# Routing comparison rebuilt as one rotated logit matmul with pairwise verdicts, with the constants, row order and semaphores around it

A Trainium2 kernel in raw Bass, reviewed for correctness before it was run.

## The reference

~~~python
import numpy as np
import jax
import jax.numpy as jnp
def _softmax(x, axis=-1):
    return jax.nn.softmax(x, axis=axis)
def _gelu(x):
    return jax.nn.gelu(x, approximate=True)
def _silu(x):
    return jax.nn.silu(x)
def _sigmoid(x):
    return jax.nn.sigmoid(x)
def _layernorm(x, axis=-1, eps=1e-05):
    m = jnp.mean(x, axis=axis, keepdims=True)
    v = jnp.var(x, axis=axis, keepdims=True)
    return (x - m) / jnp.sqrt(v + eps)
def _scatter_add(tgt, idx, src, axis=0):
    return tgt.at[idx].add(src)
def _segment_sum(src, seg, n):
    return jax.ops.segment_sum(src, seg, n)
kernel_name = 'mk_adaln_ffn_d1_seqx_r2_2e9d1d'
def setup_inputs(seed: int=0):
    np.random.seed(seed)
    _w = jnp.asarray
    def _rec_inputs():
        import jax
        import jax.numpy as jnp
        _rk = jax.random.key(seed)
        x = -0.000125 + 0.9999 * jax.random.normal(jax.random.fold_in(_rk, 1), (8, 512, 2048), jnp.float32)
        _lenS = 512 - jax.random.randint(jax.random.fold_in(_rk, 7), (8,), 0, max(1, 512 // 4) + 1, jnp.int32)
        _lenS2 = 512 - jax.random.randint(jax.random.fold_in(_rk, 8), (8,), 0, max(1, 512 // 4) + 1, jnp.int32)
        itok_B_0_23 = jax.random.randint(jax.random.fold_in(_rk, 11), (8,), 0, 24, jnp.int32)
        return (x, itok_B_0_23)
    x, itok_B_0_23 = _rec_inputs()
    def _L0_cond_setup():
        import jax, jax.numpy as jnp
        import numpy as np
        R = 16
        ALPHA = 32
        SCALING = ALPHA / R
        SLOTS = 32
        IN_F = 2048
        OUT_F = 2048
        B, T = (8, 512)
        key = jax.random.key(seed)
        k1, k2, k3, k4, k5, k6 = jax.random.split(key, 6)
        x = jax.random.normal(k1, (B, T, IN_F), dtype=jnp.float32)
        adapter_mapping = jax.random.randint(k2, (B,), 0, SLOTS, dtype=jnp.int32)
        W = jax.random.normal(k3, (OUT_F, IN_F), dtype=jnp.float32) * 0.02
        b = jax.random.normal(k4, (OUT_F,), dtype=jnp.float32) * 0.02
        lora_As = jax.random.normal(k5, (SLOTS, IN_F, R), dtype=jnp.float32) * 0.02
        lora_Bs = jax.random.normal(k6, (SLOTS, R, OUT_F), dtype=jnp.float32) * 0.02
        return {'x': x, 'adapter_mapping': adapter_mapping, 'W': W, 'b': b, 'lora_As': lora_As, 'lora_Bs': lora_Bs}
    _L0_cond_all = _L0_cond_setup()
    _L0_cond_in = {k: v for k, v in _L0_cond_all.items() if k in ('W', 'b', 'lora_As', 'lora_Bs')}
    del _L0_cond_all
    def _L0_ffn_setup():
        import jax, jax.numpy as jnp
        import numpy as np
        R = 16
        LORA_ALPHA = 16
        SCALING = LORA_ALPHA / R
        key = jax.random.key(seed)
        kx, kr, ka = jax.random.split(key, 3)
        B, S, D, DO, E = (4, 1024, 2048, 2048, 8)
        x = jax.random.normal(kx, (B, S, D), dtype=jnp.float32)
        bound_r = 1.0 / np.sqrt(D)
        route_w = jax.random.uniform(kr, (E, D), jnp.float32, -bound_r, bound_r)
        bound_a = 1.0 / np.sqrt(D)
        A = jax.random.uniform(ka, (E, R, D), jnp.float32, -bound_a, bound_a)
        kb = jax.random.fold_in(key, 7)
        Bw = jax.random.normal(kb, (E, DO, R), dtype=jnp.float32) * 0.02
        return {'x': x, 'route_w': route_w, 'A': A, 'Bw': Bw}
    _L0_ffn_all = _L0_ffn_setup()
    _L0_ffn_in = {k: v for k, v in _L0_ffn_all.items() if k in ('route_w', 'A', 'Bw')}
    del _L0_ffn_all
    return {'x': x, 'itok_B_0_23': itok_B_0_23, 'L0_cond_W': _L0_cond_in['W'], 'L0_cond_b': _L0_cond_in['b'], 'L0_cond_lora_As': _L0_cond_in['lora_As'], 'L0_cond_lora_Bs': _L0_cond_in['lora_Bs'], 'L0_ffn_route_w': _L0_ffn_in['route_w'], 'L0_ffn_A': _L0_ffn_in['A'], 'L0_ffn_Bw': _L0_ffn_in['Bw']}
def reference(x, itok_B_0_23, L0_cond_W, L0_cond_b, L0_cond_lora_As, L0_cond_lora_Bs, L0_ffn_route_w, L0_ffn_A, L0_ffn_Bw):
    import jax
    import jax.numpy as jnp
    def _L0_cond_ref(x, adapter_mapping, W, b, lora_As, lora_Bs):
        import jax, jax.numpy as jnp
        import numpy as np
        R = 16
        ALPHA = 32
        SCALING = ALPHA / R
        SLOTS = 32
        IN_F = 2048
        OUT_F = 2048
        B, T = (8, 512)
        base_out = jnp.einsum('bti,oi->bto', x, W) + b
        A = lora_As[adapter_mapping]
        Bm = lora_Bs[adapter_mapping]
        lora_h = jnp.einsum('bti,bir->btr', x, A)
        lora_out = jnp.einsum('btr,bro->bto', lora_h, Bm)
        return base_out + lora_out * SCALING
    def _L0_ffn_ref(x, route_w, A, Bw):
        import jax, jax.numpy as jnp
        import numpy as np
        R = 16
        LORA_ALPHA = 16
        SCALING = LORA_ALPHA / R
        logits = jnp.einsum('bsd,ed->bse', x, route_w)
        topk_v, topk_idx = jax.lax.top_k(logits, 1)
        E = logits.shape[-1]
        route_weight = jax.nn.one_hot(topk_idx[..., 0], E, dtype=logits.dtype) * topk_v
        h = jnp.einsum('bsd,erd->bser', x, A)
        wh = route_weight[..., None] * h
        out = jnp.einsum('bser,eor->bso', wh, Bw) * SCALING
        return out
    x = x + _L0_ffn_ref(_L0_cond_ref(x, itok_B_0_23, L0_cond_W, L0_cond_b, L0_cond_lora_As, L0_cond_lora_Bs), L0_ffn_route_w, L0_ffn_A, L0_ffn_Bw)
    return x
_drawn_inputs = setup_inputs
def setup_inputs(seed=0):
    import zlib
    import numpy as np
    out = dict(_drawn_inputs(seed))
    spreads = {}
    factors = {'L0_cond_b': 8.0, 'L0_cond_lora_As': 4.418, 'L0_cond_lora_Bs': 4.377}
    for name, (base, spread) in spreads.items():
        noise = np.random.default_rng([zlib.crc32(name.encode()), seed]).standard_normal(out[name].shape)
        drawn = base * np.exp(spread * noise) if base else spread * noise
        out[name] = jnp.asarray(drawn.astype(out[name].dtype))
    for name, factor in factors.items():
        out[name] = (out[name] * factor).astype(out[name].dtype)
    return out
~~~

## The kernel before

This version passed the check below.

~~~python
from contextlib import ExitStack
import concourse.bass as bass
from concourse import mybir
ALU = mybir.AluOpType
ACT = mybir.ActivationFunctionType
AX_X = mybir.AxisListType.X
F32 = mybir.dt.float32
F32R = mybir.dt.float32r
I32 = mybir.dt.int32
P = 128
GROUP = 32
NGROUPS = P // GROUP
def adaln_ffn(nc, xT, slot_of, W, PT, bias, loraA, loraB, BwT, outT):
    NB, NQ, _, PC, T = xT.shape
    C = NQ * PC
    NP2 = C // 2
    NWB, NWH, _, WO, WI = W.shape
    E = 8
    R = 16
    ER = E * R
    PN = ER + E
    SCALING = 32 / R
    NSLOTS = loraA.shape[0]
    BIAS_ROW = E + R
    STACK = 3 * GROUP
    XRING = 12
    WRING = 8
    SRING = 4
    NWP = NWB * NWH
    PT_PARTS = [(0, 2), (2, 4), (4, 8), (8, 12), (12, 16)]
    NPT = len(PT_PARTS)
    OPEN = NWB // 2
    ORDER = [(blk, part) for part in range(NWH) for blk in range(OPEN)] + [
        (blk, part) for blk in range(OPEN, NWB) for part in range(NWH)]
    DONE = [max(n for n in range(NWP) if ORDER[n][0] == blk) + 1 for blk in range(NWB)]
    NPIECES = NB * NQ
    assert ER == P and WI == 2 * P and NWB == NP2 and NB * R == P and BIAS_ROW < GROUP
    ctx = ExitStack()
    with ctx:
        def sb(name, shape, dt=F32, scope=ctx):
            return scope.enter_context(nc.sbuf_tensor(name, shape, dt))
        def psum(name, shape):
            return ctx.enter_context(nc.psum_tensor(name, shape, F32))
        def sem(name):
            return ctx.enter_context(nc.semaphore(name))
        phase1 = ExitStack()
        w_ring = sb("w_ring", [P, WRING, WO, WI], F32, phase1)
        phase1.close()
        x_hi = sb("x_hi", [P, SRING, 2, T], F32R)
        x_lo = sb("x_lo", [P, SRING, 2, T], F32R)
        assert WRING == 2 * SRING and WO * WI == 2 * T
        x_ring = sb("x_ring", [P, XRING, PC, T])
        lb = x_ring[:, 8, :, :].rearrange("p c t -> p (c t)").rearrange("p (b c r) -> p b c r", b=NB, c=C)
        bw_raw = x_ring[:, 9, :, :].rearrange("p c t -> p (c t)")
        lb_cols = x_ring[:, 11, :, :].rearrange("p c t -> p (c t)").rearrange("p (c b r) -> p c b r", b=NB, c=C)
        EARLY = (8, 9, 11)
        phase1 = ExitStack()
        pt = sb("pt", [P, C, PN], F32, phase1)
        g_a = sb("g_a", [GROUP, NB, PN], F32, phase1)
        bp = sb("bp", [P, PN], F32, phase1)
        pb = sb("pb", [1, PN], F32, phase1)
        warm = sb("warm", [P, T], mybir.dt.bfloat16, phase1)
        ones = sb("ones", [P, 1], F32, phase1)
        beats0 = sb("beats0", [P, E, R], F32, phase1)
        phase1.close()
        e_top = sb("e_top", [2 * GROUP, T])
        e_two = sb("e_two", [2 * GROUP, T])
        e_odd = sb("e_odd", [GROUP, T])
        e_sum = sb("e_sum", [GROUP, T])
        wh_hi = [sb(f"wh_hi{i}", [P, T], F32R) for i in range(2)]
        wh_lo = [sb(f"wh_lo{i}", [P, T], F32R) for i in range(2)]
        wh = sb("wh", [P, T])
        assert C * PN + NB * PN + 2 * PN + P + 1 + T // 2 <= 9 * T, "the second lot covers the first"
        pb_sum = [sb(f"pb_sum{i}", [P, PN]) for i in range(2)]
        bias_sb = sb("bias_sb", [P, C])
        m_hi = sb("m_hi", [P, C, ER], F32R)
        m_lo = sb("m_lo", [P, C, ER], F32R)
        ext = [sb(f"ext{i}", [P, C, GROUP]) for i in range(2)]
        la = sb("la", [P, NB, C, R])
        bw_hi = sb("bw_hi", [P, C * P], F32R)
        bw_lo = sb("bw_lo", [P, C * P], F32R)
        g_st = sb("g_st", [STACK, NB, 3, ER], F32R)
        g_h, g_own, g_rival = g_a[:, :, E:PN], g_a[:, :, 0:E].unsqueeze(3).broadcast_to([GROUP, NB, E, R]), (
            g_a[:, :, 0:E].unsqueeze(2).broadcast_to([GROUP, NB, R, E]))
        G_PARTS = ((0, g_h, lambda ap: ap), (1, g_own, lambda ap: ap.rearrange("p b (e r) -> p b e r", e=E)),
                   (2, g_rival, lambda ap: ap.rearrange("p b (r e) -> p b r e", e=E)))
        e_bias = sb("e_bias", [2 * GROUP, 1])
        e_st = sb("e_st", [STACK, T], F32R)
        slots = sb("slots", [1, NB], I32)
        beats = sb("beats", [P, ER], F32R)
        all_beaten = sb("all_beaten", [P, 1])
        ahead = sb("ahead", [P, T], F32R)
        bank_e = psum("bank_e", [P, T])
        bank_h = psum("bank_h", [P, T])
        bank_r = psum("bank_r", [P, T])
        bank_l = psum("bank_l", [P, T])
        bank_out = [psum(f"bank_out{i}", [P, 2, T]) for i in range(2)]
        d_slots, d_bias, d_bw, d_lb, d_la0, d_la = (sem(n) for n in ("d_slots", "d_bias", "d_bw", "d_lb", "d_la0", "d_la"))
        d_pt = [sem(f"d_pt{i}") for i in range(NPT)]
        d_w_first = sem("d_w_first")
        d_w = [sem(f"d_w{i}") for i in range(WRING)]
        d_x = [sem(f"d_x{i}") for i in range(XRING)]
        d_out = [sem(f"d_out{i}") for i in range(XRING)]
        d_last = sem("d_last")
        d_g = sem("d_g")
        g_zero, g_const, g_lb, g_ext = sem("g_zero"), sem("g_const"), sem("g_lb"), sem("g_ext")
        t_pb, t_bp, t_w = (sem(n) for n in ("t_pb", "t_bp", "t_w"))
        t_ext, t_main, t_log, t_rival, t_stack, t_count, t_out = (
            sem(n) for n in ("t_ext", "t_main", "t_log", "t_rival", "t_stack", "t_count", "t_out"))
        a_beats, a_bp, a_ghi, a_bw, a_m = (sem(n) for n in ("a_beats", "a_bp", "a_ghi", "a_bw", "a_m"))
        a_xhi, a_top, a_odd, a_ehi, a_log, a_wh = (sem(n) for n in ("a_xhi", "a_top", "a_odd", "a_ehi", "a_log", "a_wh"))
        v_warm, v_pb, v_glo, v_bw, v_m, v_xlo, v_two, v_sum, v_elo, v_ahead, v_w, v_wh, v_whlo, v_out = (
            sem(n) for n in ("v_warm", "v_pb", "v_glo", "v_bw", "v_m", "v_xlo", "v_two", "v_sum", "v_elo", "v_ahead", "v_w", "v_wh", "v_whlo", "v_out"))
        UNITS = [(b, 0, T) for b in range(NB - 1)] + [(NB - 1, t, T // 2) for t in (0, T // 2)]
        NU = len(UNITS)
        HELD = [2] * (NU - 1) + [3]
        def x_landed(eng, k):
            eng.wait_ge(d_x[k % XRING], 16 * (k // XRING + 1))
        def x_pair(u, j):
            b, t0, nt = UNITS[u]
            k = NQ * b + 2 * j // PC
            return x_ring[:, k % XRING, 2 * j % PC:2 * j % PC + 2, t0:t0 + nt]
        WARM_UP = 6
        BW_AT = 19
        BP_AT = 20
        EHI_AT, ELO_AT = 1, 1
        LOG_AT, COPY_AT, AHEAD_AT, COUNT_AT, W_AT = 3, 4, 5, 6, 7
        CONSTS = 1 + (2 + E - 1) + 1 + (E - 1) + 1
        def w_banks(blk):
            if blk == 2:
                return [(bank_e, 4, 1), (bank_h, 5, 1)]
            if blk == 3:
                return [(bank_r, 6, 1), (bank_l, 7, 1)]
            return [(bank_out[blk % 2], 2 * blk, 2)]
        M_LOTS = [sum(len(w_banks(b)) for b in range(blk + 1)) for blk in range(NWB)]
        def out_banks(u, j):
            nt = UNITS[u][2]
            if nt == T:
                return bank_out[j % 2][:, :, :]
            return bank_out[j // 2 % 2][:, j % 2, :].rearrange("p (i t) -> p i t", i=2)
        def pairs_added(u, j):
            if UNITS[u][2] == T:
                return NP2 * u + j - 1
            if UNITS[u - 1][2] == T and j < 4:
                return NP2 * u - 1 + j // 2
            return NP2 * u + j - 3
        block = ctx.enter_context(nc.Block())
        @block.sync
        def _(sp):
            def load_w(n):
                if n >= WRING:
                    sp.wait_ge(t_w, n - WRING + 1)
                blk, part = ORDER[n]
                if n == 0:
                    sp.dma_start(w_ring[:, 0, 0:WO // 2, :], W[blk, part, :, 0:WO // 2, :]).then_inc(d_w_first, 16)
                    sp.dma_start(w_ring[:, 0, WO // 2:WO, :], W[blk, part, :, WO // 2:WO, :]).then_inc(d_w[0], 16)
                else:
                    sp.dma_start(w_ring[:, n % WRING, :, :], W[blk, part]).then_inc(d_w[n % WRING], 16)
            def load_x(k):
                slot = k % XRING
                if k >= XRING:
                    sp.wait_ge(d_out[slot], 16 * (k // XRING))
                elif slot in EARLY:
                    sp.wait_ge(t_bp, 1)
                    sp.wait_ge(v_bw, 1)
                sp.dma_start(x_ring[:, slot, :, :], xT[k // NQ, k % NQ]).then_inc(d_x[slot], 16)
            def store(k):
                sp.wait_ge(v_out, (k + 1) * (PC // 2))
                sp.dma_start(outT[k // NQ, k % NQ], x_ring[:, k % XRING, :, :]).then_inc(d_out[k % XRING], 16)
            for n in range(NWP):
                load_w(n)
                if n in (1, 3, 5):
                    k = 2 + n // 2
                    c0, c1 = PT_PARTS[k]
                    sp.dma_start(pt[:, c0:c1, :], PT[:, c0:c1, :]).then_inc(d_pt[k], 16)
                if n == 7:
                    sp.dma_start(bias_sb[:, :], bias).then_inc(d_bias, 16)
                if n == BW_AT:
                    sp.dma_start(bw_raw, BwT).then_inc(d_bw, 16)
                if n >= NWP - 4 * NQ and n % 4 == 3:
                    load_x((n - NWP + 4 * NQ) // 4)
            for k in range(NQ, XRING):
                load_x(k)
            LAG = 2
            LAST = NPIECES - NQ
            for k in range(LAST):
                store(k)
                if k >= LAG and k - LAG + XRING < NPIECES:
                    load_x(k - LAG + XRING)
            for u in range(NB - 1, NU):
                b, t0, nt = UNITS[u]
                for j in range(NP2):
                    sp.wait_ge(v_out, NP2 * u + j + 1)
                    q, c = 2 * j // PC, 2 * j % PC
                    sp.dma_start(outT[b, q, :, c:c + 2, t0:t0 + nt], x_pair(u, j)).then_inc(d_last, 16)
            for s in range(XRING):
                sp.wait_ge(d_out[s], 16 * len(range(s, LAST, XRING)))
            sp.wait_ge(d_last, 16 * NP2 * (NU - NB + 1))
        @block.gpsimd
        def _(pool):
            zeroed = (e_bias[:, :], g_a[:, :, :], ext[0][:, :, :], ext[1][:, :, :])
            for t in zeroed:
                pool.memset(t, 0.0).then_inc(g_zero, 1)
            pool.memset(ones[:, :], 1.0).then_inc(g_const, 1)
            pool.memset(beats0[:, :, :], 1.0).then_inc(g_zero, 1)
            pool.memset(all_beaten[:, :], -0.5).then_inc(g_zero, 1)
            pool.wait_ge(g_zero, len(zeroed) + 2)
            def select(ap, keep, value, base, pattern, channel=1):
                pool.affine_select(out=ap, in_=ap, compare_op=keep, fill=value, base=base,
                                   pattern=pattern, channel_multiplier=channel).then_inc(g_const, 1)
            select(e_bias[:, :], ALU.not_equal, 1.0, -BIAS_ROW, [[0, 1]])
            select(g_a[:, :, 0:E], ALU.not_equal, 1.0, 0, [[0, NB], [-1, E]])
            select(beats0[:, :, :], ALU.is_ge, 0.0, 0, [[-R, E], [0, R]])
            pool.wait_ge(g_const, 4)
            select(beats0[:, :, :], ALU.is_ge, 0.0, -1, [[R + 1, E], [0, R]], -1)
            for e in range(1, E):
                pool.wait_ge(g_const, 4 + e)
                select(beats0[:, 0:e, :], ALU.not_equal, -1.0, -R * e, [[-1, e], [0, R]])
            for e in range(1, E):
                if e >= 2:
                    pool.wait_ge(g_const, 4 + E + e - 1)
                select(all_beaten[:, :], ALU.is_ge, e - 0.5, R * e - 1, [[0, 1]], -1)
            pool.wait_ge(d_lb, 16 * NB)
            pool.tensor_copy(lb_cols, lb.rearrange("p b c r -> p c b r")).then_inc(g_lb, 1)
            def load_ext(u):
                if u == 2:
                    pool.wait_ge(d_la, 16 * (NB - 2))
                if u >= 2:
                    pool.wait_ge(t_ext, u - 1)
                pool.tensor_copy(ext[u % 2][:, :, E:E + R], la[:, UNITS[u][0], :, :]).then_inc(g_ext, 1)
            pool.wait_ge(d_la0, 16 * 2)
            for u in range(NU):
                load_ext(u)
        @block.scalar
        def _(act):
            for k in range(2):
                c0, c1 = PT_PARTS[k]
                act.dma_start(pt[:, c0:c1, :], PT[:, c0:c1, :]).then_inc(d_pt[k], 16)
            act.dma_start(slots[:, :], slot_of).then_inc(d_slots, 16)
            act.wait_ge(d_slots, 16)
            slot = [act.value_load(slots[0:1, b:b + 1], min_val=0, max_val=NSLOTS - 1) for b in range(NB)]
            def load_a(b0, b1):
                for b in range(b0, b1):
                    act.dma_start(la[:, b, :, :].rearrange("p c r -> p (c r)"),
                                  loraA[bass.ds(slot[b], 1), :, :].rearrange("s p n -> p (s n)")).then_inc(
                                      d_la0 if b < 2 else d_la, 16)
            def copy(out, in_, done):
                act.activation(out, in_, ACT.Copy).then_inc(done, 1)
            def m_block(n):
                act.wait_ge(t_w, DONE[n])
                for bank, c, k in w_banks(n):
                    sums = bank[:, :, 0:PN] if k == 2 else bank[:, 0:PN].unsqueeze(1)
                    copy(m_hi[:, c:c + k, :], sums[:, :, E:PN], a_m)
                    for i in range(2):
                        copy(ext[i][:, c:c + k, 0:E], sums[:, :, 0:E], a_m)
            def split_hi(u, j):
                b, _, nt = UNITS[u]
                g = NP2 * u + j
                if u == 0 and j < SRING:
                    act.wait_ge(t_w, NWP - WRING + j + 1)
                elif g >= SRING:
                    act.wait_ge(t_main, g - SRING + 1)
                x_landed(act, NQ * b + 2 * j // PC)
                copy(x_hi[:, g % SRING, :, 0:nt], x_pair(u, j), a_xhi)
            act.wait_ge(g_const, CONSTS)
            copy(beats[:, :], beats0[:, :, :].rearrange("p e r -> p (e r)"), a_beats)
            for n in range(NWB):
                if n == 0:
                    act.wait_ge(t_w, 2)
                    for b in range(NB):
                        act.dma_start(lb[:, b, :, :].rearrange("p c r -> p (c r)"),
                                      loraB[bass.ds(slot[b], 1), :, :].rearrange("s p n -> p (s n)")).then_inc(d_lb, 16)
                    load_a(0, 2)
                if n == BP_AT // NWH:
                    act.wait_ge(t_bp, 1)
                    act.activation(bp[:, :], bank_l[:, 0:PN], ACT.Copy, scale=float(SCALING)).then_inc(a_bp, 1)
                    act.wait_ge(t_pb, 1)
                    copy(pb[:, :], bank_r[0:1, 0:PN], a_bp)
                    act.wait_ge(a_bp, 2)
                    for b in range(NB):
                        act.dma_start(g_a[E:E + R, b, :], bp[b * R:(b + 1) * R, :]).then_inc(d_g, 16)
                    act.dma_start(g_a[BIAS_ROW:BIAS_ROW + 1, :, :], pb[:, :].unsqueeze(1).broadcast_to([1, NB, PN])).then_inc(d_g, 16)
                    load_a(2, NB)
                if n == NWB - 2:
                    act.wait_ge(d_g, 16 * (NB + 1))
                    for k, part, form in G_PARTS:
                        for i in range(2):
                            copy(form(g_st[i * GROUP:(i + 1) * GROUP, :, k, :]), part, a_ghi)
                if n == NWB - 3:
                    act.wait_ge(d_bw, 16)
                    copy(bw_hi[:, :], bw_raw, a_bw)
                if n == NWB - 1:
                    for j in range(SRING):
                        split_hi(0, j)
                m_block(n)
            for u, (b, _, nt) in enumerate(UNITS):
                act.wait_ge(t_ext, u + 1)
                if u >= 1:
                    act.wait_ge(v_two, u)
                act.activation(e_top[:, 0:nt], bank_e[2 * GROUP:4 * GROUP, 0:nt], ACT.Identity,
                               bias=e_bias[:, 0:1]).then_inc(a_top, 1)
                for j in range(NP2):
                    if j == 0:
                        act.wait_ge(v_two, u + 1)
                        if u >= 1:
                            act.wait_ge(v_sum, u)
                        copy(e_odd[:, 0:nt], e_two[GROUP:2 * GROUP, 0:nt], a_odd)
                    if j == EHI_AT:
                        act.wait_ge(v_sum, u + 1)
                        if u >= 1:
                            act.wait_ge(t_stack, u)
                        copy(e_st[0:GROUP, 0:nt], e_sum[:, 0:nt], a_ehi)
                        copy(e_st[2 * GROUP:3 * GROUP, 0:nt], e_sum[:, 0:nt], a_ehi)
                    if j == COPY_AT:
                        act.wait_ge(t_log, u + 1)
                        if u >= 1:
                            act.wait_ge(v_whlo, u)
                        copy(wh[:, 0:nt], bank_l[:, 0:nt], a_log)
                    if j < SRING:
                        split_hi(u, SRING + j)
                    elif u + 1 < NU:
                        split_hi(u + 1, j - SRING)
                act.wait_ge(v_wh, u + 1)
                if u >= 2:
                    act.wait_ge(t_out, NP2 * (u - 1))
                copy(wh_hi[u % 2][:, 0:nt], wh[:, 0:nt], a_wh)
        @block.vector
        def _(dve):
            def sub(out, a, b, done):
                dve.tensor_tensor(out, a, b, ALU.subtract).then_inc(done, 1)
            def m_block(n):
                for i, (bank, c, k) in enumerate(w_banks(n)):
                    sums = bank[:, :, 0:PN] if k == 2 else bank[:, 0:PN].unsqueeze(1)
                    dve.wait_ge(a_m, 3 * (M_LOTS[n] - len(w_banks(n)) + i + 1))
                    sub(m_lo[:, c:c + k, :], sums[:, :, E:PN], m_hi[:, c:c + k, :], v_m)
            def split_lo(u, j):
                nt = UNITS[u][2]
                g = NP2 * u + j
                if u == 0 and j < SRING:
                    dve.wait_ge(t_w, NWP - SRING + j + 1)
                elif g >= SRING:
                    dve.wait_ge(t_main, g - SRING + 1)
                dve.wait_ge(a_xhi, g + 1)
                sub(x_lo[:, g % SRING, :, 0:nt], x_pair(u, j), x_hi[:, g % SRING, :, 0:nt], v_xlo)
            dve.memset(warm[:, :], 0.0).then_inc(v_warm, 1)
            dve.wait_ge(d_bias, 16)
            for c in range(C):
                for k in range(NPT):
                    if c == PT_PARTS[k][0]:
                        dve.wait_ge(d_pt[k], 16)
                if c == 0:
                    dve.tensor_scalar(pb_sum[0][:, :], pt[:, 0, :], bias_sb[:, 0:1], None, ALU.mult).then_inc(v_pb, 1)
                else:
                    dve.wait_ge(v_pb, c)
                    dve.scalar_tensor_tensor(out=pb_sum[c % 2][:, :], in0=pt[:, c, :], scalar=bias_sb[:, c:c + 1],
                                             in1=pb_sum[(c - 1) % 2][:, :], op0=ALU.mult, op1=ALU.add).then_inc(v_pb, 1)
            for n in range(NWB):
                if n == NWB - 2:
                    for k, part, form in G_PARTS:
                        dve.wait_ge(a_ghi, 2 * k + 1)
                        sub(form(g_st[2 * GROUP:3 * GROUP, :, k, :]), part, form(g_st[0:GROUP, :, k, :]), v_glo)
                if n == NWB - 3:
                    dve.wait_ge(a_bw, 1)
                    sub(bw_lo[:, :], bw_raw, bw_hi[:, :], v_bw)
                if n == NWB - 1:
                    for j in range(SRING - 1):
                        split_lo(0, j)
                m_block(n)
            def sum_two(u):
                nt = UNITS[u][2]
                dve.wait_ge(a_top, u + 1)
                if u >= 1:
                    dve.wait_ge(a_odd, u)
                dve.tensor_tensor(e_two[:, 0:nt], bank_e[0:2 * GROUP, 0:nt], e_top[:, 0:nt], ALU.add).then_inc(v_two, 1)
            def sum_all(u):
                nt = UNITS[u][2]
                dve.wait_ge(a_odd, u + 1)
                if u >= 1:
                    dve.wait_ge(a_ehi, 2 * u)
                dve.tensor_tensor(e_sum[:, 0:nt], e_two[0:GROUP, 0:nt], e_odd[:, 0:nt], ALU.add).then_inc(v_sum, 1)
            def split_e(u):
                nt = UNITS[u][2]
                dve.wait_ge(a_ehi, 2 * u + 1)
                if u >= 1:
                    dve.wait_ge(t_stack, u)
                sub(e_st[GROUP:2 * GROUP, 0:nt], e_sum[:, 0:nt], e_st[0:GROUP, 0:nt], v_elo)
            def compare(u):
                nt = UNITS[u][2]
                dve.wait_ge(a_log, u + 1)
                dve.wait_ge(t_rival, u + 1)
                if u >= 1:
                    dve.wait_ge(t_count, u)
                dve.tensor_tensor(ahead[:, 0:nt], wh[:, 0:nt], bank_r[:, 0:nt], ALU.is_gt).then_inc(v_ahead, 1)
            def weight(u):
                nt = UNITS[u][2]
                dve.wait_ge(t_count, u + 1)
                dve.scalar_tensor_tensor(out=wh[:, 0:nt], in0=bank_r[:, 0:nt], scalar=all_beaten[:, 0:1], in1=wh[:, 0:nt],
                                         op0=ALU.is_ge, op1=ALU.mult).then_inc(v_w, 1)
            def weigh(u):
                nt = UNITS[u][2]
                dve.wait_ge(t_main, NP2 * (u + 1))
                dve.wait_ge(v_w, u + 1)
                dve.tensor_tensor(wh[:, 0:nt], bank_h[:, 0:nt], wh[:, 0:nt], ALU.mult).then_inc(v_wh, 1)
            def weigh_lo(u):
                nt = UNITS[u][2]
                dve.wait_ge(a_wh, u + 1)
                sub(wh_lo[u % 2][:, 0:nt], wh[:, 0:nt], wh_hi[u % 2][:, 0:nt], v_whlo)
            def add_x(u, j):
                x = x_pair(u, j)
                dve.wait_ge(t_out, NP2 * u + j + 1)
                dve.tensor_tensor(x, out_banks(u, j), x, ALU.add).then_inc(v_out, 1)
            dve.wait_ge(g_const, CONSTS)
            split_lo(0, SRING - 1)
            for u in range(NU):
                for j in range(NP2):
                    if j == 0:
                        sum_two(u)
                        sum_all(u)
                    if j == ELO_AT:
                        split_e(u)
                    if j == AHEAD_AT:
                        compare(u)
                    if j == W_AT:
                        weight(u)
                    if j < SRING:
                        split_lo(u, SRING + j)
                    elif u + 1 < NU:
                        split_lo(u + 1, j - SRING)
                    if u >= 1 and 1 <= j <= NP2 - HELD[u]:
                        add_x(u - 1, j - 1)
                weigh(u)
                if u >= 1:
                    add_x(u - 1, NP2 - HELD[u])
                weigh_lo(u)
                if u >= 1:
                    for j in range(NP2 - HELD[u] + 1, NP2):
                        add_x(u - 1, j)
            for j in range(NP2):
                add_x(NU - 1, j)
        @block.tensor
        def _(pe):
            mm = pe.matmul
            def w_piece(n):
                blk, part = ORDER[n]
                if part == 0 and blk >= OPEN:
                    pe.wait_ge(v_m, M_LOTS[blk - OPEN if blk < OPEN + 2 else blk - 2])
                halves = ((0, WO // 2), (WO // 2, WO)) if n == 0 else ((0, WO),)
                for o0, o1 in halves:
                    if o1 == WO:
                        pe.wait_ge(d_w[n % WRING], 16 * (n // WRING + 1))
                    else:
                        pe.wait_ge(d_w_first, 16)
                    for i in range(2):
                        bank = w_banks(blk)[i][0][:, 0:PN] if len(w_banks(blk)) == 2 else w_banks(blk)[0][0][:, i, 0:PN]
                        for o in range(o0, o1):
                            k = part * WO + o
                            for p in range(NPT):
                                if blk == 0 and i == 0 and k == PT_PARTS[p][0]:
                                    pe.wait_ge(d_pt[p], 16)
                            last = mm(bank, w_ring[:, n % WRING, o, i * P:(i + 1) * P],
                                      pt[:, k, :], start=(k == 0), stop=(k == C - 1))
                last.then_inc(t_w, 1)
            pe.wait_ge(v_warm, 1)
            for _ in range(WARM_UP):
                mm(bank_h[:, :], warm[:, 0:P], warm[:, :], start=True, stop=True)
            for n in range(BP_AT):
                w_piece(n)
            pe.wait_ge(g_lb, 1)
            pe.wait_ge(v_m, M_LOTS[OPEN - 1])
            for c in range(C):
                last = mm(bank_l[:, 0:PN], lb_cols[:, c, :, :].rearrange("p b r -> p (b r)"), pt[:, c, :],
                          start=(c == 0), stop=(c == C - 1))
            last.then_inc(t_bp, 1)
            pe.wait_ge(v_pb, C)
            pe.wait_ge(g_const, CONSTS)
            mm(bank_r[0:1, 0:PN], ones[:, :], pb_sum[(C - 1) % 2][:, :], start=True, stop=True).then_inc(t_pb, 1)
            for n in range(BP_AT, NWP):
                w_piece(n)
            def out_pair(u, j):
                nt = UNITS[u][2]
                if u == 0 and j < 2:
                    pe.wait_ge(v_m, M_LOTS[-1])
                else:
                    pe.wait_ge(v_out, pairs_added(u, j))
                if u == 0 and j == 0:
                    pe.wait_ge(v_bw, 1)
                if j == 0:
                    pe.wait_ge(v_whlo, u + 1)
                hi, lo = wh_hi[u % 2][:, 0:nt], wh_lo[u % 2][:, 0:nt]
                for i in range(2):
                    o = slice((2 * j + i) * P, (2 * j + i + 1) * P)
                    out = out_banks(u, j)[:, i, :]
                    mm(out, bw_hi[:, o], hi, start=True, stop=False)
                    mm(out, bw_hi[:, o], lo, start=False, stop=False)
                    last = mm(out, bw_lo[:, o], hi, start=False, stop=True)
                last.then_inc(t_out, 1)
            pe.wait_ge(v_glo, 3)
            pe.wait_ge(a_ghi, 6)
            pe.wait_ge(a_beats, 1)
            for u, (b, _, nt) in enumerate(UNITS):
                pe.wait_ge(g_ext, u + 1)
                if u >= 1:
                    pe.wait_ge(a_top, u)
                    pe.wait_ge(v_two, u)
                for r in range(C // NGROUPS):
                    for g in range(NGROUPS):
                        c = r * NGROUPS + g
                        if c % PC == 0:
                            x_landed(pe, NQ * b + c // PC)
                        if u == 0 and c % 2 == 0:
                            pe.wait_ge(a_m, 3 * M_LOTS[c // 2])
                        last = mm(bank_e[g * GROUP:(g + 1) * GROUP, 0:nt], ext[u % 2][:, c, :], x_pair(u, c // 2)[:, c % 2, :],
                                  start=(r == 0), stop=(r == C // NGROUPS - 1))
                last.then_inc(t_ext, 1)
                if u >= 1:
                    pe.wait_ge(v_wh, u)
                else:
                    pe.wait_ge(v_m, M_LOTS[-1])
                h = bank_h[:, 0:nt]
                for j in range(NP2):
                    g = NP2 * u + j
                    pe.wait_ge(v_xlo, g + 1)
                    for i in range(2):
                        c = 2 * j + i
                        hi, lo = x_hi[:, g % SRING, i, 0:nt], x_lo[:, g % SRING, i, 0:nt]
                        mm(h, m_hi[:, c, :], hi, start=(c == 0), stop=False)
                        mm(h, m_hi[:, c, :], lo, start=False, stop=False)
                        last = mm(h, m_lo[:, c, :], hi, start=False, stop=(c == C - 1))
                    last.then_inc(t_main, 1)
                    if j == LOG_AT:
                        pe.wait_ge(a_ehi, 2 * (u + 1))
                        pe.wait_ge(v_elo, u + 1)
                        if u >= 1:
                            pe.wait_ge(a_log, u)
                            pe.wait_ge(v_w, u)
                        e_all = e_st[:, 0:nt]
                        mm(bank_l[:, 0:nt], g_st[:, b, 1, :], e_all, start=True, stop=True).then_inc(t_log, 1)
                        mm(bank_r[:, 0:nt], g_st[:, b, 2, :], e_all, start=True, stop=True).then_inc(t_rival, 1)
                        mm(h, g_st[:, b, 0, :], e_all, start=False, stop=False).then_inc(t_stack, 1)
                    if u >= 1 and 1 <= j <= NP2 - HELD[u]:
                        out_pair(u - 1, j - 1)
                    if j == COUNT_AT:
                        pe.wait_ge(v_ahead, u + 1)
                        mm(bank_r[:, 0:nt], beats[:, :], ahead[:, 0:nt], start=True, stop=True).then_inc(t_count, 1)
                if u >= 1:
                    for j in range(NP2 - HELD[u], NP2):
                        out_pair(u - 1, j)
            for j in range(NP2):
                out_pair(NU - 1, j)
def kernel(x, itok_B_0_23, L0_cond_W, L0_cond_b, L0_cond_lora_As, L0_cond_lora_Bs, L0_ffn_route_w, L0_ffn_A, L0_ffn_Bw):
    import numpy as np
    import concourse.bacc as bacc
    from concourse.bass_utils import run_bass_kernel_spmd
    x, slot_of, W, bias, loraA, loraB, route_w, A, Bw = (np.asarray(a) for a in (
        x, itok_B_0_23, L0_cond_W, L0_cond_b, L0_cond_lora_As, L0_cond_lora_Bs, L0_ffn_route_w, L0_ffn_A, L0_ffn_Bw))
    nb, t, d = x.shape
    dout, din = W.shape
    nslots, _, r = loraA.shape
    e = route_w.shape[0]
    c, pc, wblock, wo = d // P, 4, 2 * P, 4
    arrays = {
        "xT": x.reshape(nb, t, c // pc, pc, P).transpose(0, 2, 4, 3, 1),
        "slot_of": slot_of.reshape(1, nb),
        "W": W.reshape(dout // (wo * P), wo, P, din // wblock, wblock).transpose(3, 0, 2, 1, 4),
        "PT": np.concatenate([route_w, A.reshape(e * r, dout)]).reshape(e * r + e, dout // P, P).transpose(2, 1, 0),
        "bias": bias.reshape(dout // P, P).T,
        "loraA": loraA.reshape(nslots, c, P, r).transpose(0, 2, 1, 3).reshape(nslots, P, c * r),
        "loraB": loraB.reshape(nslots, r, dout // P, P).transpose(0, 3, 2, 1).reshape(nslots, P, dout // P * r),
        "BwT": Bw.transpose(0, 2, 1).reshape(e * r, dout),
    }
    arrays = {name: np.ascontiguousarray(a) for name, a in arrays.items()}
    nc = bacc.Bacc("TRN2", target_bir_lowering=False, num_devices=1)
    ins = [nc.dram_tensor(name, a.shape, mybir.dt.from_np(a.dtype), kind="ExternalInput").ap() for name, a in arrays.items()]
    outT = nc.dram_tensor("outT", arrays["xT"].shape, F32, kind="ExternalOutput").ap()
    adaln_ffn(nc, *ins, outT)
    got = run_bass_kernel_spmd(nc, [arrays], core_ids=[0]).results[0]["outT"]
    return np.ascontiguousarray(got.transpose(0, 4, 1, 3, 2).reshape(nb, t, d))
~~~

## The change

The change drops the separate rival matmul. One matmul now fills 128 rows of `bank_l`: the upper 64 hold each expert's logit eight times, and the lower 64 hold the same logits rotated by one to eight places, so a 64-row compare yields every pairwise result. A rebuilt `beats` matrix with a constant row turns those results into a signed verdict tested against zero, which keeps the lowest-index rule for ties. The rows of A and Bw are permuted on the host to match, `g_a` carries the logit columns twice so that a sliding access pattern can read the rotation, and preparation of `beats` moves to later in ScalarE's setup.

~~~diff
--- before.py
+++ after.py
@@ -22,8 +22,12 @@
     SCALING = 32 / R
     NSLOTS = loraA.shape[0]
     BIAS_ROW = E + R
     STACK = 3 * GROUP
+    HALF = P // 2
+    TURNS = HALF // E
+    XN = E + PN
+    JUDGES = HALF + GROUP
     XRING = 12
     WRING = 8
     SRING = 4
     NWP = NWB * NWH
@@ -55,41 +59,46 @@
         lb_cols = x_ring[:, 11, :, :].rearrange("p c t -> p (c t)").rearrange("p (c b r) -> p c b r", b=NB, c=C)
         EARLY = (8, 9, 11)
         phase1 = ExitStack()
         pt = sb("pt", [P, C, PN], F32, phase1)
-        g_a = sb("g_a", [GROUP, NB, PN], F32, phase1)
-        bp = sb("bp", [P, PN], F32, phase1)
-        pb = sb("pb", [1, PN], F32, phase1)
+        g_a = sb("g_a", [GROUP, NB, XN], F32, phase1)
+        bp = sb("bp", [P, XN], F32, phase1)
+        pb = sb("pb", [1, XN], F32, phase1)
         warm = sb("warm", [P, T], mybir.dt.bfloat16, phase1)
         ones = sb("ones", [P, 1], F32, phase1)
-        beats0 = sb("beats0", [P, E, R], F32, phase1)
+        beats0 = sb("beats0", [P, 2, E], F32, phase1)
         phase1.close()
         e_top = sb("e_top", [2 * GROUP, T])
         e_two = sb("e_two", [2 * GROUP, T])
         e_odd = sb("e_odd", [GROUP, T])
         e_sum = sb("e_sum", [GROUP, T])
         wh_hi = [sb(f"wh_hi{i}", [P, T], F32R) for i in range(2)]
         wh_lo = [sb(f"wh_lo{i}", [P, T], F32R) for i in range(2)]
         wh = sb("wh", [P, T])
-        assert C * PN + NB * PN + 2 * PN + P + 1 + T // 2 <= 9 * T, "the second lot covers the first"
+        assert C * PN + NB * XN + 2 * XN + 2 * E + 1 + T // 2 <= 9 * T, "the second lot covers the first"
         pb_sum = [sb(f"pb_sum{i}", [P, PN]) for i in range(2)]
         bias_sb = sb("bias_sb", [P, C])
         m_hi = sb("m_hi", [P, C, ER], F32R)
         m_lo = sb("m_lo", [P, C, ER], F32R)
         ext = [sb(f"ext{i}", [P, C, GROUP]) for i in range(2)]
         la = sb("la", [P, NB, C, R])
         bw_hi = sb("bw_hi", [P, C * P], F32R)
         bw_lo = sb("bw_lo", [P, C * P], F32R)
-        g_st = sb("g_st", [STACK, NB, 3, ER], F32R)
-        g_h, g_own, g_rival = g_a[:, :, E:PN], g_a[:, :, 0:E].unsqueeze(3).broadcast_to([GROUP, NB, E, R]), (
-            g_a[:, :, 0:E].unsqueeze(2).broadcast_to([GROUP, NB, R, E]))
-        G_PARTS = ((0, g_h, lambda ap: ap), (1, g_own, lambda ap: ap.rearrange("p b (e r) -> p b e r", e=E)),
-                   (2, g_rival, lambda ap: ap.rearrange("p b (r e) -> p b r e", e=E)))
+        g_st = sb("g_st", [STACK, NB, 2, ER], F32R)
+        def upper(ap):
+            return ap[:, :, 0:E].unsqueeze(2).broadcast_to([ap.shape[0], ap.shape[1], TURNS, E])
+        def lower(ap):
+            view = upper(ap[:, :, 1:1 + E])
+            return bass.AP(view.tensor, view.offset, [view.ap[0], view.ap[1], [1, TURNS], view.ap[3]])
+        def turns(ap):
+            return ap.rearrange("p b (k e) -> p b k e", e=E)
+        G_PARTS = ((g_a[:, :, XN - ER:XN], lambda st: st[:, :, 0, :]),
+                   (upper(g_a[:, :, :]), lambda st: turns(st[:, :, 1, 0:HALF])),
+                   (lower(g_a[:, :, :]), lambda st: turns(st[:, :, 1, HALF:ER])))
         e_bias = sb("e_bias", [2 * GROUP, 1])
         e_st = sb("e_st", [STACK, T], F32R)
         slots = sb("slots", [1, NB], I32)
         beats = sb("beats", [P, ER], F32R)
-        all_beaten = sb("all_beaten", [P, 1])
         ahead = sb("ahead", [P, T], F32R)
         bank_e = psum("bank_e", [P, T])
         bank_h = psum("bank_h", [P, T])
         bank_r = psum("bank_r", [P, T])
@@ -104,10 +113,10 @@
         d_last = sem("d_last")
         d_g = sem("d_g")
         g_zero, g_const, g_lb, g_ext = sem("g_zero"), sem("g_const"), sem("g_lb"), sem("g_ext")
         t_pb, t_bp, t_w = (sem(n) for n in ("t_pb", "t_bp", "t_w"))
-        t_ext, t_main, t_log, t_rival, t_stack, t_count, t_out = (
-            sem(n) for n in ("t_ext", "t_main", "t_log", "t_rival", "t_stack", "t_count", "t_out"))
+        t_ext, t_main, t_log, t_stack, t_count, t_out = (
+            sem(n) for n in ("t_ext", "t_main", "t_log", "t_stack", "t_count", "t_out"))
         a_beats, a_bp, a_ghi, a_bw, a_m = (sem(n) for n in ("a_beats", "a_bp", "a_ghi", "a_bw", "a_m"))
         a_xhi, a_top, a_odd, a_ehi, a_log, a_wh = (sem(n) for n in ("a_xhi", "a_top", "a_odd", "a_ehi", "a_log", "a_wh"))
         v_warm, v_pb, v_glo, v_bw, v_m, v_xlo, v_two, v_sum, v_elo, v_ahead, v_w, v_wh, v_whlo, v_out = (
             sem(n) for n in ("v_warm", "v_pb", "v_glo", "v_bw", "v_m", "v_xlo", "v_two", "v_sum", "v_elo", "v_ahead", "v_w", "v_wh", "v_whlo", "v_out"))
@@ -124,9 +133,9 @@
         BW_AT = 19
         BP_AT = 20
         EHI_AT, ELO_AT = 1, 1
         LOG_AT, COPY_AT, AHEAD_AT, COUNT_AT, W_AT = 3, 4, 5, 6, 7
-        CONSTS = 1 + (2 + E - 1) + 1 + (E - 1) + 1
+        CONSTS = 1 + 2 + 1 + 2 * (E - 1) + E
         def w_banks(blk):
             if blk == 2:
                 return [(bank_e, 4, 1), (bank_h, 5, 1)]
             if blk == 3:
@@ -201,26 +210,26 @@
             zeroed = (e_bias[:, :], g_a[:, :, :], ext[0][:, :, :], ext[1][:, :, :])
             for t in zeroed:
                 pool.memset(t, 0.0).then_inc(g_zero, 1)
             pool.memset(ones[:, :], 1.0).then_inc(g_const, 1)
-            pool.memset(beats0[:, :, :], 1.0).then_inc(g_zero, 1)
-            pool.memset(all_beaten[:, :], -0.5).then_inc(g_zero, 1)
-            pool.wait_ge(g_zero, len(zeroed) + 2)
+            pool.memset(beats0[:, :, :], 0.0).then_inc(g_zero, 1)
+            pool.wait_ge(g_zero, len(zeroed) + 1)
             def select(ap, keep, value, base, pattern, channel=1):
                 pool.affine_select(out=ap, in_=ap, compare_op=keep, fill=value, base=base,
                                    pattern=pattern, channel_multiplier=channel).then_inc(g_const, 1)
             select(e_bias[:, :], ALU.not_equal, 1.0, -BIAS_ROW, [[0, 1]])
-            select(g_a[:, :, 0:E], ALU.not_equal, 1.0, 0, [[0, NB], [-1, E]])
-            select(beats0[:, :, :], ALU.is_ge, 0.0, 0, [[-R, E], [0, R]])
-            pool.wait_ge(g_const, 4)
-            select(beats0[:, :, :], ALU.is_ge, 0.0, -1, [[R + 1, E], [0, R]], -1)
-            for e in range(1, E):
-                pool.wait_ge(g_const, 4 + e)
-                select(beats0[:, 0:e, :], ALU.not_equal, -1.0, -R * e, [[-1, e], [0, R]])
-            for e in range(1, E):
-                if e >= 2:
-                    pool.wait_ge(g_const, 4 + E + e - 1)
-                select(all_beaten[:, :], ALU.is_ge, e - 0.5, R * e - 1, [[0, 1]], -1)
+            for twice in range(2):
+                select(g_a[:, :, twice * E:(twice + 1) * E], ALU.not_equal, 1.0, 0, [[0, NB], [-1, E]])
+            for k in range(TURNS - 1):
+                n = k + 1
+                if k >= 1:
+                    pool.wait_ge(g_const, 4 + 2 * k)
+                select(beats0[:, :, E - n:E], ALU.not_equal, 1.0, -(TURNS * k + E - n), [[0, 2], [-1, n]])
+                pool.wait_ge(g_const, 4 + 2 * k + 1)
+                select(beats0[:, :, 0:n], ALU.not_equal, -1.0, -(TURNS * k + E - n), [[0, 2], [-1, n]])
+            for e in range(E):
+                pool.wait_ge(g_const, 4 + 2 * (E - 1) + e)
+                select(beats0[:, :, e:e + 1], ALU.not_equal, 0.5 - e, -HALF, [[0, 2], [0, 1]])
             pool.wait_ge(d_lb, 16 * NB)
             pool.tensor_copy(lb_cols, lb.rearrange("p b c r -> p c b r")).then_inc(g_lb, 1)
             def load_ext(u):
                 if u == 2:
@@ -261,10 +270,8 @@
                 elif g >= SRING:
                     act.wait_ge(t_main, g - SRING + 1)
                 x_landed(act, NQ * b + 2 * j // PC)
                 copy(x_hi[:, g % SRING, :, 0:nt], x_pair(u, j), a_xhi)
-            act.wait_ge(g_const, CONSTS)
-            copy(beats[:, :], beats0[:, :, :].rearrange("p e r -> p (e r)"), a_beats)
             for n in range(NWB):
                 if n == 0:
                     act.wait_ge(t_w, 2)
                     for b in range(NB):
@@ -272,21 +279,28 @@
                                       loraB[bass.ds(slot[b], 1), :, :].rearrange("s p n -> p (s n)")).then_inc(d_lb, 16)
                     load_a(0, 2)
                 if n == BP_AT // NWH:
                     act.wait_ge(t_bp, 1)
-                    act.activation(bp[:, :], bank_l[:, 0:PN], ACT.Copy, scale=float(SCALING)).then_inc(a_bp, 1)
+                    act.activation(bp[:, E:XN], bank_l[:, 0:PN], ACT.Copy, scale=float(SCALING)).then_inc(a_bp, 1)
+                    act.activation(bp[:, 0:E], bank_l[:, 0:E], ACT.Copy, scale=float(SCALING)).then_inc(a_bp, 1)
                     act.wait_ge(t_pb, 1)
-                    copy(pb[:, :], bank_r[0:1, 0:PN], a_bp)
-                    act.wait_ge(a_bp, 2)
+                    copy(pb[:, E:XN], bank_r[0:1, 0:PN], a_bp)
+                    copy(pb[:, 0:E], bank_r[0:1, 0:E], a_bp)
+                    act.wait_ge(a_bp, 4)
                     for b in range(NB):
                         act.dma_start(g_a[E:E + R, b, :], bp[b * R:(b + 1) * R, :]).then_inc(d_g, 16)
-                    act.dma_start(g_a[BIAS_ROW:BIAS_ROW + 1, :, :], pb[:, :].unsqueeze(1).broadcast_to([1, NB, PN])).then_inc(d_g, 16)
+                    act.dma_start(g_a[BIAS_ROW:BIAS_ROW + 1, :, :], pb[:, :].unsqueeze(1).broadcast_to([1, NB, XN])).then_inc(d_g, 16)
                     load_a(2, NB)
                 if n == NWB - 2:
                     act.wait_ge(d_g, 16 * (NB + 1))
-                    for k, part, form in G_PARTS:
+                    for part, form in G_PARTS:
                         for i in range(2):
-                            copy(form(g_st[i * GROUP:(i + 1) * GROUP, :, k, :]), part, a_ghi)
+                            copy(form(g_st[i * GROUP:(i + 1) * GROUP, :, :, :]), part, a_ghi)
+                    act.wait_ge(g_const, CONSTS)
+                    judge, verdict = beats0[:, :, :].rearrange("p b e -> p (b e)").unsqueeze(1), beats[:, :].unsqueeze(1)
+                    copy(turns(verdict[:, :, 0:HALF]), upper(judge), a_beats)
+                    copy(turns(verdict[:, :, HALF:ER]), lower(judge), a_beats)
+                    copy(ahead[HALF:JUDGES, :], ones[HALF:JUDGES, :].broadcast_to([GROUP, T]), a_beats)
                 if n == NWB - 3:
                     act.wait_ge(d_bw, 16)
                     copy(bw_hi[:, :], bw_raw, a_bw)
                 if n == NWB - 1:
@@ -355,11 +369,11 @@
                     dve.scalar_tensor_tensor(out=pb_sum[c % 2][:, :], in0=pt[:, c, :], scalar=bias_sb[:, c:c + 1],
                                              in1=pb_sum[(c - 1) % 2][:, :], op0=ALU.mult, op1=ALU.add).then_inc(v_pb, 1)
             for n in range(NWB):
                 if n == NWB - 2:
-                    for k, part, form in G_PARTS:
+                    for k, (part, form) in enumerate(G_PARTS):
                         dve.wait_ge(a_ghi, 2 * k + 1)
-                        sub(form(g_st[2 * GROUP:3 * GROUP, :, k, :]), part, form(g_st[0:GROUP, :, k, :]), v_glo)
+                        sub(form(g_st[2 * GROUP:3 * GROUP, :, :, :]), part, form(g_st[0:GROUP, :, :, :]), v_glo)
                 if n == NWB - 3:
                     dve.wait_ge(a_bw, 1)
                     sub(bw_lo[:, :], bw_raw, bw_hi[:, :], v_bw)
                 if n == NWB - 1:
@@ -386,16 +400,15 @@
                 sub(e_st[GROUP:2 * GROUP, 0:nt], e_sum[:, 0:nt], e_st[0:GROUP, 0:nt], v_elo)
             def compare(u):
                 nt = UNITS[u][2]
                 dve.wait_ge(a_log, u + 1)
-                dve.wait_ge(t_rival, u + 1)
                 if u >= 1:
                     dve.wait_ge(t_count, u)
-                dve.tensor_tensor(ahead[:, 0:nt], wh[:, 0:nt], bank_r[:, 0:nt], ALU.is_gt).then_inc(v_ahead, 1)
+                dve.tensor_tensor(ahead[0:HALF, 0:nt], wh[0:HALF, 0:nt], bank_l[HALF:P, 0:nt], ALU.is_gt).then_inc(v_ahead, 1)
             def weight(u):
                 nt = UNITS[u][2]
                 dve.wait_ge(t_count, u + 1)
-                dve.scalar_tensor_tensor(out=wh[:, 0:nt], in0=bank_r[:, 0:nt], scalar=all_beaten[:, 0:1], in1=wh[:, 0:nt],
+                dve.scalar_tensor_tensor(out=wh[:, 0:nt], in0=bank_r[:, 0:nt], scalar=0.0, in1=wh[:, 0:nt],
                                          op0=ALU.is_ge, op1=ALU.mult).then_inc(v_w, 1)
             def weigh(u):
                 nt = UNITS[u][2]
                 dve.wait_ge(t_main, NP2 * (u + 1))
@@ -495,9 +508,9 @@
                     last = mm(out, bw_lo[:, o], hi, start=False, stop=True)
                 last.then_inc(t_out, 1)
             pe.wait_ge(v_glo, 3)
             pe.wait_ge(a_ghi, 6)
-            pe.wait_ge(a_beats, 1)
+            pe.wait_ge(a_beats, 3)
             for u, (b, _, nt) in enumerate(UNITS):
                 pe.wait_ge(g_ext, u + 1)
                 if u >= 1:
                     pe.wait_ge(a_top, u)
@@ -531,18 +544,19 @@
                         pe.wait_ge(a_ehi, 2 * (u + 1))
                         pe.wait_ge(v_elo, u + 1)
                         if u >= 1:
                             pe.wait_ge(a_log, u)
-                            pe.wait_ge(v_w, u)
+                            pe.wait_ge(v_ahead, u)
                         e_all = e_st[:, 0:nt]
                         mm(bank_l[:, 0:nt], g_st[:, b, 1, :], e_all, start=True, stop=True).then_inc(t_log, 1)
-                        mm(bank_r[:, 0:nt], g_st[:, b, 2, :], e_all, start=True, stop=True).then_inc(t_rival, 1)
                         mm(h, g_st[:, b, 0, :], e_all, start=False, stop=False).then_inc(t_stack, 1)
                     if u >= 1 and 1 <= j <= NP2 - HELD[u]:
                         out_pair(u - 1, j - 1)
                     if j == COUNT_AT:
                         pe.wait_ge(v_ahead, u + 1)
-                        mm(bank_r[:, 0:nt], beats[:, :], ahead[:, 0:nt], start=True, stop=True).then_inc(t_count, 1)
+                        if u >= 1:
+                            pe.wait_ge(v_w, u)
+                        mm(bank_r[:, 0:nt], beats[0:JUDGES, :], ahead[0:JUDGES, 0:nt], start=True, stop=True).then_inc(t_count, 1)
                 if u >= 1:
                     for j in range(NP2 - HELD[u], NP2):
                         out_pair(u - 1, j)
             for j in range(NP2):
@@ -557,17 +571,20 @@
     dout, din = W.shape
     nslots, _, r = loraA.shape
     e = route_w.shape[0]
     c, pc, wblock, wo = d // P, 4, 2 * P, 4
+    half = P // 2
+    turned = np.array([(i // half, i % half // e, i % e) for i in range(P)])
+    rows = np.where(turned[:, 0] == 1, turned[:, 2] + turned[:, 1] + 1, turned[:, 2]) % e * r + half // e * turned[:, 0] + turned[:, 1]
     arrays = {
         "xT": x.reshape(nb, t, c // pc, pc, P).transpose(0, 2, 4, 3, 1),
         "slot_of": slot_of.reshape(1, nb),
         "W": W.reshape(dout // (wo * P), wo, P, din // wblock, wblock).transpose(3, 0, 2, 1, 4),
-        "PT": np.concatenate([route_w, A.reshape(e * r, dout)]).reshape(e * r + e, dout // P, P).transpose(2, 1, 0),
+        "PT": np.concatenate([route_w, A.reshape(e * r, dout)[rows]]).reshape(e * r + e, dout // P, P).transpose(2, 1, 0),
         "bias": bias.reshape(dout // P, P).T,
         "loraA": loraA.reshape(nslots, c, P, r).transpose(0, 2, 1, 3).reshape(nslots, P, c * r),
         "loraB": loraB.reshape(nslots, r, dout // P, P).transpose(0, 3, 2, 1).reshape(nslots, P, dout // P * r),
-        "BwT": Bw.transpose(0, 2, 1).reshape(e * r, dout),
+        "BwT": Bw.transpose(0, 2, 1).reshape(e * r, dout)[rows],
     }
     arrays = {name: np.ascontiguousarray(a) for name, a in arrays.items()}
     nc = bacc.Bacc("TRN2", target_bir_lowering=False, num_devices=1)
     ins = [nc.dram_tensor(name, a.shape, mybir.dt.from_np(a.dtype), kind="ExternalInput").ap() for name, a in arrays.items()]
~~~

## The check

The check is the build for the chip, then a run in the instruction-level simulator with its race detector on. The run must end, and the outputs must be finite and agree with the reference within bounds. The ways it can end:

A. it passes
B. a data race: two accesses to the same memory (SBUF, PSUM or DRAM) that nothing orders, a PSUM bank conflict among them
C. a semaphore race: a wait that different increments can meet, or an increment or clear that is not ordered with a wait and can change what the wait sees
D. deadlock or hang: instructions wait on each other for ever, whether the build finds the cycle, the simulator stops, or the run times out
E. NaN or inf turns up in an output or on the way
F. wrong values: finite, but they differ from the reference by more than the check allows
G. a read of memory that was never written or still holds another tile's data, or an access out of bounds
H. the build refuses the kernel: no space, an operand or instruction that the hardware rules do not allow, or a check of the builder such as low-precision accumulation
I. the chip stops the program with an error

## The review, before the run

**Row order and verdict.** Upper row 8k+e holds logit e. Lower row 64+8k+e reads column 1+k+e of the doubled logits, which is expert (e+k+1)%8. The host's `rows` gives expert·16 + 8·half + k, so each (expert, r) pair appears once, and A and Bw use the same order.

In `beats0`, row 8k+e with e ≥ 7−k gets +1 for expert e and −1 for f = e+k+1−8 < e. This covers every pair e > f once. Row 64 adds 0.5−e, so the sum is ≥ 0 only for the first maximum. Rows 56–63 and 65–95 stay zero. The constants are exact, and both logit copies come from the same values.

**Bounds and shapes.** `lower` reaches column 15, within the 144 columns of `g_a` and the 16 of `beats0`. Operands keep three free dims, as before. The overlay needs 3889 words of 4608. `compare` starts at partition 0 in SBUF and 64 in PSUM. The Trainium skill's VectorE page limits differing start partitions between two SBUF inputs, which this is not.

**Counts.**
- `g_const`: 4 + 14 + 8 = 26 = `CONSTS`; each dependent Pool select waits for the full count before it.
- `g_zero`: 5 increments, wait 5.
- `a_bp`: 4 of 4. `a_ghi`: 6. `v_glo`: 3. `a_beats`: 3.
- `t_rival` has no waiter left.

**Main loop.**
- `bank_l`: PE rewrites it after `a_log` ≥ u and `v_ahead` ≥ u, which covers both readers. DVE's read waits for `a_log`, so it does not meet ScalarE in the bank.
- `bank_r`: only the count matmul writes it, after `pe.wait_ge(v_w, u)`.
- `ahead`: `compare` waits `t_count` ≥ u. Rows 64–95 are written once, and PE waits `a_beats` ≥ 3.
- `wh`: ScalarE's copy waits for `v_whlo`.
- `e_st`: `t_stack` still follows the log matmul.
- No new wait cycle: log, copy, compare and count run in the old order.

**`g_a`.** The DMAs into it follow `t_pb`, and PE reaches that only after `pe.wait_ge(g_const, CONSTS)`. This is safe.

**Least trust: `ext` during setup.** Pool clears all of `ext[0]` and `ext[1]` through `zeroed`, counted on `g_zero`. ScalarE writes the same bytes in `m_block`: `copy(ext[i][:, c:c + k, 0:E], sums[:, :, 0:E], a_m)`.

Before the change, ScalarE opened with `act.wait_ge(g_const, CONSTS)`. Pool waits on `g_zero` before its selects, so that one wait also ordered the clears ahead of every `m_block`. The wait now sits under `n == NWB - 2`, which is n = 6. `m_block(0)` runs at n = 0.

Ahead of `m_block(0)` ScalarE waits only on `d_slots`, `t_w` ≥ 2 and `t_w` ≥ `DONE[0]` = 13.
- PE's pieces 0–12 wait only on `v_warm`, `d_w_first`, `d_w` and `d_pt`. Their `v_m` wait starts with block 4.
- DVE's `v_warm` depends on nothing from Pool.
- SP's W loads for these pieces and its PT loads depend on nothing from Pool.
- `d_lb` runs from ScalarE's DMAs to Pool, the wrong direction.

The first path from Pool to ScalarE is `g_lb` → PE → `t_bp`, waited on at n = `BP_AT // NWH` = 5. Blocks 0 to 4 therefore write `ext` with no order against the memsets. Blocks 5 to 7 are covered.

In time the memsets probably finish long before thirteen W pieces arrive, so the values would likely be right. Only a semaphore orders two engines, however, and a detector that follows ordering sees an unordered write pair on `ext`. The `beats0` memset shares `g_zero` with the clears, so its full count is 5. Waiting for 5, or keeping the old wait in place, would close it.

A 9%, B 80%, C 2%, D 1%, E 1%, F 2%, G 1%, H 4%, I 0%.

Forecast: B

## The result

The version failed with a data race.

~~~text
RaceCondition: Single-core race (core 0)
WRITE(ext0) without proper synchronization with prior op WRITE(ext0) which is Pool instruction #7, but this WRITE is only synchronized with Pool instructions through #4.
Prior Instruction I-277 :  PL Memset out=[dt.float32@ext0_set:[[512, 128], [1, 512]]] mode=Const constant=0  update:S[g_zero]++1
Current Instruction I-521 : ACT Activation out=[dt.float32@ext0_set:[[512, 128], [32, 2], [1, 8]]] in=[dt.float32@bank_out0_set:[[1024, 128], [512, 2], [1, 8]], 0, 1, 0] func=ActivationFunctionType.Copy  update:S[a_m]++1
~~~

## The repair

A later version passed the same check. Against the failing version:

~~~diff
--- before.py
+++ after.py
@@ -134,6 +134,7 @@
         BP_AT = 20
         EHI_AT, ELO_AT = 1, 1
         LOG_AT, COPY_AT, AHEAD_AT, COUNT_AT, W_AT = 3, 4, 5, 6, 7
+        ZEROED = 5
         CONSTS = 1 + 2 + 1 + 2 * (E - 1) + E
         def w_banks(blk):
             if blk == 2:
@@ -212,7 +213,7 @@
                 pool.memset(t, 0.0).then_inc(g_zero, 1)
             pool.memset(ones[:, :], 1.0).then_inc(g_const, 1)
             pool.memset(beats0[:, :, :], 0.0).then_inc(g_zero, 1)
-            pool.wait_ge(g_zero, len(zeroed) + 1)
+            pool.wait_ge(g_zero, ZEROED)
             def select(ap, keep, value, base, pattern, channel=1):
                 pool.affine_select(out=ap, in_=ap, compare_op=keep, fill=value, base=base,
                                    pattern=pattern, channel_multiplier=channel).then_inc(g_const, 1)
@@ -271,6 +272,7 @@
                     act.wait_ge(t_main, g - SRING + 1)
                 x_landed(act, NQ * b + 2 * j // PC)
                 copy(x_hi[:, g % SRING, :, 0:nt], x_pair(u, j), a_xhi)
+            act.wait_ge(g_zero, ZEROED)
             for n in range(NWB):
                 if n == 0:
                     act.wait_ge(t_w, 2)
@@ -286,6 +288,7 @@
                     copy(pb[:, E:XN], bank_r[0:1, 0:PN], a_bp)
                     copy(pb[:, 0:E], bank_r[0:1, 0:E], a_bp)
                     act.wait_ge(a_bp, 4)
+                    act.wait_ge(g_const, 4)
                     for b in range(NB):
                         act.dma_start(g_a[E:E + R, b, :], bp[b * R:(b + 1) * R, :]).then_inc(d_g, 16)
                     act.dma_start(g_a[BIAS_ROW:BIAS_ROW + 1, :, :], pb[:, :].unsqueeze(1).broadcast_to([1, NB, XN])).then_inc(d_g, 16)
~~~

## Which parts matter

Each of these was run through the same check:

- only the part of the repair at lines 137 to 137 (from `CONSTS = 1 + 2 + 1 + 2 * (E - 1) + E`) of the failing version: failed with a data race, as before
- only the part of the repair at lines 289 to 289 (from `for b in range(NB):`) of the failing version: failed with a data race, as before
- the repair without its part at lines 215 to 215 (from `pool.wait_ge(g_zero, len(zeroed) + 1)`) of the failing version: passed the check
- the repair without its part at lines 274 to 274 (from `for n in range(NWB):`) of the failing version: failed with a data race, as before
- the repair without its part at lines 289 to 289 (from `for b in range(NB):`) of the failing version: passed the check

## Why

**The fault.** Pool clears both `ext` buffers at the start: `zeroed` lists `ext[0][:, :, :]` and `ext[1][:, :, :]`, and each memset increments `g_zero`. ScalarE later writes columns `0:E` of the same buffers in `m_block`: `copy(ext[i][:, c:c + k, 0:E], sums[:, :, 0:E], a_m)`. Nothing orders the clear before the copy for the early blocks.

**What ordered it before.** ScalarE used to run `act.wait_ge(g_const, CONSTS)` before its block loop. The wait was written for the copy of `beats0` into `beats`, but it did a second job. Pool waits for all of `g_zero` before its first `select`, and the old `CONSTS` of 19 is reached only when every select has completed. Reaching 19 therefore implied that the clears were done.

The change moves that wait, together with the `beats` copies, under `if n == NWB - 2:`, which is n = 6. `m_block(0)` runs at n = 0.

**What remains ahead of `m_block(0)`.** ScalarE waits on `d_slots`, then `t_w` ≥ 2, then `t_w` ≥ `DONE[0]` = 13. PE's pieces 0 to 12 wait only on `v_warm`, `d_w_first`, `d_w` and `d_pt`, and none of these passes through Pool's memsets. The first later path from Pool is `g_lb` to PE to `t_bp`, which ScalarE awaits at n = `BP_AT // NWH` = 5. By the code, blocks 0 to 4 are exposed, for `ext[1]` as well as `ext[0]`. The tool stops at one pair.

**The message.** The current instruction is a Copy from `bank_out0` into `ext0`, two chunks of eight columns, with `update:S[a_m]++1`. That is the `ext[0]` copy of a two-column block, and block 0 is the first of these in code order. The prior one is Pool #7, the memset of `ext0`. It is the third of the four `zeroed` memsets. If Pool's numbers run on without a gap, #5 is `e_bias` and #6 is `g_a`, so "through #4" covers none of the kernel's own memsets. What instructions #1 to #4 are is not shown.

**The repair.** The line that matters is `act.wait_ge(g_zero, ZEROED)` before `for n in range(NWB):`. `g_zero` receives exactly five increments, four from `zeroed` and one from the `beats0` memset, so 5 can be met only when all the clears have completed. This restores a real order and cures the fault; it does not merely silence the detector. It cannot block in a cycle, since those memsets wait for nothing.

The runs agree. The repair without this wait fails as before. The line `ZEROED = 5` alone also fails, being only the name that the wait needs.

**What has no part in it.** Replacing `len(zeroed) + 1` by `ZEROED` in Pool leaves the value 5 unchanged, and the repair passes without it. `act.wait_ge(g_const, 4)` before the DMAs into `g_a` is not needed: alone it leaves the race, and the repair passes without it. Those DMAs already follow `t_pb`, which PE signals after `pe.wait_ge(g_const, CONSTS)`.

**Not settled.** The new wait together with its constant and nothing else was not run, though each of the other two parts could be left out singly. Moving the old `g_const` wait back ahead of the loop was not run. A wait for 4 was not run. No failing run was carried on past this race, so it is only the repaired version and its two reduced forms that passed which show the rest of the rebuilt comparison passing the check.

## On a chip

The hazard exists on a chip too: the engines run independently and only semaphores order them (the Trainium skill's "Trainium Architecture — The Big Picture"), and a clear that landed after the copy would zero router columns of `ext` and spoil the logits. By the code the memsets start at once while the copy waits for thirteen W pieces, so harm looks unlikely in practice; nothing shown was run on a chip.

## The review in hindsight

The review was right in letter and cause, and named the same pair of writes that the tool reported. The deciding step was to ask what else the moved wait had ordered: "Pool waits on `g_zero` before its selects, so that one wait also ordered the clears ahead of every `m_block`." It then followed the waits ahead of `m_block(0)` back through PE, DVE and SP and found none that passes through Pool.

Its remedy of waiting for 5 is the one the repair uses. Its finding that the DMAs into `g_a` are safe is borne out by the repair passing without the extra `g_const` wait. Its claim that blocks 5 to 7 are covered rests on the code alone, since the tool reported only the first pair.

## What to carry to other kernels

When a wait is moved later or removed, list everything that it ordered, including what the signalling engine had itself waited for earlier, and not only the operand it was written for. Then take each access that now runs ahead of it and trace its remaining waits back to every earlier conflicting access to the same bytes, initial clears included. A clear that probably finishes long before still needs a semaphore path; here a wait for all five increments of `g_zero` gave one.
